# A change to a kernel

A Trainium2 kernel in raw Bass. Each change is traced through the code before it is run; then its result is given, and at the end why.

## The inputs

From the reference program:

~~~python
kernel_name = 'mk_gnn_preln_d1_gnn_r8_4cb004'
~~~

The reference program's inputs, by name, type and shape:

~~~text
x: float32 [6250, 96]
src: int32 [100000]
dst: int32 [100000]
edge_attr_4: float32 [100000, 4]
L0_gnn_W_node: float32 [96, 96]
L0_gnn_b_node: float32 [96]
L0_gnn_g_node: float32 [96]
L0_gnn_beta_node: float32 [96]
L0_gnn_W_edge: float32 [4, 96]
L0_gnn_b_edge: float32 [96]
L0_gnn_g_edge: float32 [96]
L0_gnn_beta_edge: float32 [96]
L0_gnn_W_msg: float32 [288, 96]
L0_gnn_b_msg: float32 [96]
L0_gnn_g_msg: float32 [96]
L0_gnn_beta_msg: float32 [96]
~~~

## The kernel

This version passes the check below. Parts that the changes do not touch are left out, as marked.

~~~python
import concourse.bass as bass
from concourse import mybir
from contextlib import ExitStack
N, E, C, EF = 6250, 100000, 96, 4
P = 128
TILE = P
TPG = 4
GROUP = TPG * TILE
NG = -(-E // GROUP)
NTILES = NG * TPG
LAST_EDGES = E - (NG - 1) * GROUP
LAST_TILES = -(-LAST_EDGES // TILE)
LAST_ROWS = LAST_EDGES - (LAST_TILES - 1) * TILE
EP = NG * GROUP
WIN = 96
NB = -(-(N + WIN) // P)
NP = NB * P
NQ = -(-NB // 4)
EPS = 1e-5
STACK = (("hi", "hi"), ("hi", "mid"), ("hi", "lo"), ("mid", "hi"), ("mid", "mid"), ("lo", "hi"))
EROWS = EF + 1
KROWS = len(STACK) * EROWS
TWIN = 30
REL_T, REL_G = KROWS, KROWS + 3
KX = KROWS + 6
ROWS, ROW_F = EP // 1024, 1024
ROW_LAST = E - (ROWS - 1) * ROW_F
SPLIT_F = EROWS * EP // P
OFF_N, OFF_F = 8, SPLIT_F // 8
REL_N = 2 * ROW_F // GROUP
BODY = 4
LOOPS = NG // BODY
RAW = 12
RING = 60
AHEAD = 3
IDX_W = NTILES
LN_CHUNK = 10
RAW_CHUNK = 2
NODE_CHUNK = -(-N // LOOPS)
GEN_WINS = -(-N // WIN)
M1 = C + 1
RAMP_AT = P
WN_AT = RAMP_AT + WIN
BM_AT = WN_AT + 4 * C
VEC_AT = BM_AT + C
HOT_AT = VEC_AT + 7
PACKED = HOT_AT + TWIN + WIN
P1_LOOPS = NG // 8
P1_TAIL = NG % 8 // 2
Q_LOOPS = 3
RAW_LOOPS = 3
P1_PEELED = Q_LOOPS + RAW_LOOPS
MLP_CHUNK = N // (P1_LOOPS + 1)
HW = WIN + C + 1
W_GATHER, W_SCALES, W_DIAG = (8, 4), 9, 2
def graph_layer(nc, x_rows, x_nodes, x_t, src_cols, dst_cols, dst_rows, row_bases, tile_bases, edge_rows, packed, w_edge,
                out_t):
    fp32, bf16, i32 = mybir.dt.float32, mybir.dt.bfloat16, mybir.dt.int32
    ALU, ACT, AX = mybir.AluOpType, mybir.ActivationFunctionType, mybir.AxisListType.X
    p_table = nc.dram_tensor("p_table", (NP, C), fp32, kind="Internal").ap()
    q_table = nc.dram_tensor("q_table", (NP, C), fp32, kind="Internal").ap()
    x_stack = nc.dram_tensor("x_stack", (KX, EP), bf16, kind="Internal").ap()
    with ExitStack() as ctx:
        def sb(name, shape, dt=fp32):
            return ctx.enter_context(nc.sbuf_tensor(name, shape, dt))
        def sem(name):
            return ctx.enter_context(nc.semaphore(name))
        ring = sb("ring", [P, RING * TPG * C])
        splits_at = RING * TPG * C - -(-3 * SPLIT_F // 2)
        node_at = splits_at - NB * C
        splits_slot, node_slot = splits_at // (TPG * C), node_at // (TPG * C)
        zn = ring[:, node_at:splits_at].rearrange("p (b c) -> p b c", c=C)
        raw = ring[:, 0:RAW * TPG * C].rearrange("p (b c) -> p b c", c=C)
        splits = ring[:, splits_at:splits_at + 3 * SPLIT_F // 2].bitcast(bf16).rearrange("p (s f) -> p s f", s=3)
        big_a = sb("big_a", [P, NP])
        h_t, agg = big_a[:, :], big_a[0:M1, :]
# ... lines 77 to 79 left out
        xs = sb("xs", [P, 4, 2 * GROUP], bf16)
        src_idx = sb("src_idx", [P, NTILES], i32)
        bases = sb("bases", [1, NG + NTILES], i32)
        row_base = sb("row_base", [ROWS, 10], i32)
        row_first = sb("row_first", [ROWS, 10])
        r_sb = sb("r_sb", [P, 2, 2 * GROUP])
        rel_sq = r_sb[0:ROWS, :, :]
        hm = sb("hm", [P, BODY, TPG, HW])
        rel_out = hm[:, :, :, :].rearrange("p j t w -> p (j t w)").bitcast(bf16)[0:ROWS, 0:6 * ROW_F].rearrange(
            "p (k f) -> p k f", k=6)
        w3q = sb("w3q", [P, BODY, TPG, C])
        dst_i = w3q[:, :, :, :].rearrange("p j t c -> p (j t c)").bitcast(i32)[0:ROWS, 0:ROW_F]
        hot_n = sb("hot_n", [P, 2, GROUP])
        zeros = sb("zeros", [P, NP // 10])
        gram = sb("gram", [M1, M1])
        gen_i = sb("gen_i", [P, TPG], i32)
        far4 = sb("far4", [P, TPG])
        edge_st = sb("edge_st", [C, NG, 6])
        node_st = sb("node_st", [C, P1_LOOPS + 1, 6])
        ln_buf = sb("ln_buf", [P, 2, 6 * (NB + RAW * TPG)])
        ln_st = ln_buf[:, 0, :].rearrange("p (b s) -> p b s", s=6)
        ln_w = ln_buf[:, 1, :].rearrange("p (s b) -> p s b", s=6)
        ident_b = sb("ident_b", [P, P], bf16)
        ones = sb("ones", [P, 1])
        pk = sb("pk", [P, PACKED])
        ident, ramp = pk[:, 0:P], pk[:, RAMP_AT:RAMP_AT + WIN]
        wn, w1, w2 = (pk[:, WN_AT + k * C:WN_AT + (k + 1) * C] for k in range(3))
        w3 = pk[0:C, WN_AT + 3 * C:WN_AT + 4 * C]
        bm_row, vec = pk[0:M1, BM_AT:BM_AT + C], pk[0:C, VEC_AT:VEC_AT + 7]
        we5 = sb("we5", [EROWS, M1])
        we_split = sb("we_split", [EROWS, 3, M1], bf16)
        we_stack = sb("we_stack", [P, P], bf16)
        hot_coef = sb("hot_coef", [P, WIN], bf16)
        sc = sb("sc", [C, 16])
        t_col = sb("t_col", [C, M1])
        fold = sb("fold", [C, M1])
        diag = sb("diag", [C, C])
        s_diag = sb("s_diag", [M1, C])
# ... lines 118 to 120 left out
        pa = ctx.enter_context(nc.psum_tensor("pa", [P, 2, 512], fp32))
        pb = ctx.enter_context(nc.psum_tensor("pb", [P, 2, 512], fp32))
        pc = ctx.enter_context(nc.psum_tensor("pc", [P, 2, 512], fp32))
        pd = ctx.enter_context(nc.psum_tensor("pd", [P, 2, 512], fp32))
        B_NODE, G_NODE, BT_NODE, G_EDGE, BT_EDGE, G_MSG, BT_MSG = range(7)
# ... lines 126 to 130 left out
        src_first = sem("src_first")
        src_in = sem("src_in")
        zeroed = sem("zeroed")
        h_zeroed = sem("h_zeroed")
# ... lines 135 to 144 left out
        ln_sqrt = sem("ln_sqrt")
        z_ready = sem("z_ready")
        z_turned = sem("z_turned")
        z_scales = sem("z_scales")
# ... lines 149 to 151 left out
        p_kept = sem("p_kept")
        p_stored = sem("p_stored")
        q_made = sem("q_made")
        q_kept = sem("q_kept")
# ... lines 156 to 159 left out
        split_step = sem("split_step")
        raw_done = [sem(f"raw_done{k}") for k in range(RAW // RAW_CHUNK)]
        agg_zeroed = sem("agg_zeroed")
        stack_stored = sem("stack_stored")
        we_ready = sem("we_ready")
        we_placed = sem("we_placed")
        bad_ready = sem("bad_ready")
        bad_counted = sem("bad_counted")
        flag_ready = sem("flag_ready")
        res_in = sem("res_in")
        sqrt_asked = sem("sqrt_asked")
        sqrt_done = sem("sqrt_done")
        shift_ready = sem("shift_ready")
        shift_made = sem("shift_made")
        p1_x = [sem(f"p1_x{k}") for k in range(4)]
        p1_lin = sem("p1_lin")
        p1_relu = sem("p1_relu")
        p1_stat = sem("p1_stat")
        main_ready = sem("main_ready")
        gather_done = [sem(f"gather_done{k}") for k in range(4)]
        gathered = sem("gathered")
        x_main = [sem(f"x_main{k}") for k in range(2)]
        q_in = [sem(f"q_in{k}") for k in range(4)]
        edge_lin = sem("edge_lin")
        edge_relu = sem("edge_relu")
        hot_lin = sem("hot_lin")
        hot_built = sem("hot_built")
        pre_summed = sem("pre_summed")
        pre_added = sem("pre_added")
        msg_relu = sem("msg_relu")
        win_summed = sem("win_summed")
        win_added = sem("win_added")
        gram_added = sem("gram_added")
        node_added = sem("node_added")
        gen_turn = sem("gen_turn")
        gen_x = sem("gen_x")
        gen_rows = sem("gen_rows")
# ... lines 197 to 214 left out
        N_LN = NB // LN_CHUNK
        N_RAW = RAW // RAW_CHUNK
        N_RAW_EARLY = N_RAW - Q_LOOPS
        def at(i, j):
            return i + j // BODY, j % BODY
        def num(i, j):
            return i * BODY + j
        def exists(i, j):
            return not isinstance(i, int) or 0 <= num(i, j) < NG
        def wait(eng, s, value):
            if not isinstance(value, int) or value > 0:
                eng.wait_ge(s, value)
        def tiles(i, j):
            return LAST_TILES if isinstance(i, int) and num(i, j) == NG - 1 else TPG
        def passes(eng, body):
            body(0)
            with eng.Fori(1, LOOPS - 1) as i:
                body(i)
            body(LOOPS - 1)
        assert MLP_CHUNK * (P1_LOOPS + 1) == N and NQ <= 4 * Q_LOOPS + 1
        assert RAW == 4 * RAW_LOOPS and N_RAW == N_RAW_EARLY + Q_LOOPS
        def p1_passes(eng, body, tail):
            for i in range(P1_PEELED):
                body(i)
            with eng.Fori(P1_PEELED, P1_LOOPS) as i:
                body(i)
            tail(P1_LOOPS)
        def p1_quads(i, k):
            if not isinstance(i, int) or i >= Q_LOOPS:
                return []
            u = 4 * i + k
            return [q for q in (u, u + 1) if q < NQ and (q == u or u == 4 * Q_LOOPS - 1)]
        def p1_raw_turn(i, k):
            return [NQ + 4 * (i - Q_LOOPS) + k] if isinstance(i, int) and Q_LOOPS <= i < P1_PEELED else []
        def p1_raw_table(i, k):
            return [q for t in p1_raw_turn(i, k) for q in (t - 1, t) if q >= NQ and (q < t or t == NQ + RAW - 1)]
        def p1_raw_ln(i):
            return [N_LN + N_RAW_EARLY + i] if isinstance(i, int) and i < Q_LOOPS else []
        def node_cols(i):
            return min(NODE_CHUNK, N - i * NODE_CHUNK) if isinstance(i, int) else NODE_CHUNK
        def quad(q):
            return min(4, NB - 4 * q) if q < NQ else TPG
        def rows_of(q):
            return zn[:, 4 * q:4 * q + quad(q), :] if q < NQ else raw[:, (q - NQ) * TPG:(q - NQ + 1) * TPG, :]
        def h_of(q):
            return h_t[:, 512 * q:512 * q + 128 * quad(q)] if q < NQ else hot_n[:, q % 2, :]
        def turned(q):
            return pb[0:C, q % 2, 0:128 * quad(q)] if q < NQ else pd[0:C, 1, :]
        def ln_blocks(c):
            if c < N_LN:
                return zn[:, c * LN_CHUNK:(c + 1) * LN_CHUNK, :], c * LN_CHUNK, LN_CHUNK
            k = (c - N_LN) * RAW_CHUNK * TPG
            return raw[:, k:k + RAW_CHUNK * TPG, :], NB + k, RAW_CHUNK * TPG
        def ln_quads(c):
            if c >= N_LN:
                return range(NQ + (c - N_LN) * RAW_CHUNK, NQ + (c - N_LN + 1) * RAW_CHUNK)
            return [q for q in range(NQ) if c * LN_CHUNK < 4 * q + quad(q) <= (c + 1) * LN_CHUNK]
        def ln_by_act(c):
            return LN_CHUNK // 2 if c < N_LN else 0
        def nodes(q):
            return min(512, N - 512 * q)
        def part_at(k):
            return pa[:, k % 2, :]
        def out_bank(q):
            return (pc, pb)[q % 4 // 2][0:C, q % 2, 0:nodes(q)]
        block = ctx.enter_context(nc.Block())
        @block.sync
        def _(sp):
            def stack_rows(k):
                rows = x_stack[k * EROWS:(k + 1) * EROWS, :].rearrange("r e -> (r e)")
                return rows.rearrange("(p f) -> p f", p=P)
            sp.dma_start(src_idx[:, 0:RAW * TPG], src_cols[:, 0:RAW * TPG]).then_inc(src_first, 16)
            for c in range(NB // LN_CHUNK):
                b0 = c * LN_CHUNK
# ... lines 289 to 292 left out
            sp.dma_start(edge_f, edge_rows).then_inc(edge_in, 16)
            for q in range(NQ):
                sp.wait_ge(p_kept, q + 1)
                sp.dma_start(p_table[512 * q:512 * q + 128 * quad(q), :].rearrange("(b p) c -> p b c", p=P),
                             zn[:, 4 * q:4 * q + quad(q), :]).then_inc(p_stored, 16)
            for s, name in enumerate(("hi", "mid", "lo")):
                sp.wait_ge(split_step, 2 * s + 1)
                for k, (part, _) in enumerate(STACK):
                    if part == name:
                        sp.dma_start(stack_rows(k), splits[:, s, :]).then_inc(stack_stored, 16)
            sp.wait_ge(stack_stored, 16 * len(STACK))
            sp.wait_ge(rel_ready, 1)
            for k in range(6):
                sp.dma_start(x_stack[KROWS + k:KROWS + k + 1, :].rearrange("r (p f) -> p (r f)", p=ROWS),
                             rel_out[:, k, :]).then_inc(rel_stored, 16)
            def load_p1(i, units=4):
                for k in range(units):
                    u = i * 4 + k
                    wait(sp, p1_lin, u - 3)
                    sp.dma_start(xs[0:KROWS, k, :], x_stack[0:KROWS, bass.ts(u, 2 * GROUP)]).then_inc(p1_x[k], 16)
                if isinstance(i, int) and 0 < i <= Q_LOOPS:
                    for q in [q for j in range(4) for q in p1_quads(i - 1, j)]:
                        sp.wait_ge(q_kept, q + 1)
                        sp.dma_start(q_table[512 * q:512 * q + 128 * quad(q), :].rearrange("(b p) c -> p b c", p=P),
                                     rows_of(q)).then_inc(q_stored, 16)
            for i in range(P1_PEELED + 1):
                load_p1(i)
            with sp.Fori(P1_PEELED + 1, P1_LOOPS) as i:
                load_p1(i)
            load_p1(P1_LOOPS, P1_TAIL)
            sp.wait_ge(node_made, P1_LOOPS + 1)
            sp.wait_ge(zeroed, 1)
            sp.dma_start(agg[0:C, :].rearrange("c (a b) -> c a b", b=NP // 10),
                         zeros[0:C, :].unsqueeze(1).to_broadcast([C, 10, NP // 10])).then_inc(agg_zeroed, 16)
            sp.dma_start(agg[C:M1, :].rearrange("c (a b) -> c a b", b=NP // 16),
                         zeros[C:M1, 0:NP // 16].unsqueeze(1).to_broadcast([1, 16, NP // 16])).then_inc(agg_zeroed, 16)
            def load_res(i):
                wait(sp, node_added, i)
                n = node_cols(i)
                sp.dma_start(res[:, 0:n], x_t[:, bass.ds(i * NODE_CHUNK, n)]).then_inc(res_in, 16)
            sp.wait_ge(p1_lin, NG // 2)
            sp.wait_ge(q_stored, 16 * NQ)
            sp.wait_ge(rel_stored, 16 * 6)
            sp.wait_ge(main_ready, 1)
            sp.wait_ge(flag_ready, 1)
            outside = sp.value_load(flag[0:1, 0:1], min_val=0, max_val=2 * P)
            with sp.If(outside < 1):
                for g in range(NG):
                    i, j = at(0, g)
                    if g % 2 == 0:
                        wait(sp, hot_lin, g - 2)
                        sp.dma_start(xs[0:KX, j // 2, :], x_stack[:, g * GROUP:(g + 2) * GROUP]).then_inc(
                            x_main[j // 2], 16)
                        _, at_node = nc.values_load_multi_w_load_instructions(
                            bases[0:1, NG + g * TPG:NG + (g + 2) * TPG], [mybir.EngineType.SP], min_val=0,
                            max_val=N - 1,
                            skip_runtime_bounds_check_because="a node of an edge, below N by the kind of input")
                    wait(sp, pre_summed, g - 3)
                    for t in range(tiles(0, g)):
                        sp.dma_start(w3q[M1:M1 + TWIN, j, t, :],
                                     q_table[bass.ds(at_node[g % 2 * TPG + t], TWIN), :]).then_inc(q_in[j], 16)
                    if j == BODY - 1:
                        load_res(i)
            with sp.Else():
                with sp.Fori(0, NG) as g:
                    sp.wait_ge(gen_turn, g + 1)
                    sp.dma_start(xs[0:KX, 0, 0:GROUP], x_stack[:, bass.ds(g * GROUP, GROUP)]).then_inc(gen_x, 16)
                    sp.dma_start(gen_i[:, :], dst_cols[:, bass.ds(g * TPG, TPG)]).then_inc(gen_dst, 16)
                    sp.dma_start(src_idx[:, 0:TPG], src_cols[:, bass.ds(g * TPG, TPG)]).then_inc(gen_dst, 16)
                passes(sp, load_res)
            for q in range(NQ):
                sp.wait_ge(out_ready, q + 1)
                sp.dma_start(out_t[:, 512 * q:512 * q + nodes(q)], node_t[:, 512 * q:512 * q + nodes(q)]).then_inc(
                    out_stored, 16)
            sp.wait_ge(out_stored, 16 * NQ)
        @block.gpsimd
        def _(pool):
            def gather(g, table, done):
                for t in range(tiles(0, g)):
                    tile = g * TPG + t
                    row_gather(tile % (RING * TPG), table, src_idx[:, tile:tile + 1], done)
            def row_gather(tile, table, idx, done):
                nc.gpsimd.indirect_dma_start(
                    out=ring[:, tile * C:(tile + 1) * C], out_offset=None, in_=table,
                    in_offset=bass.IndirectOffsetOnAxis(ap=idx, axis=0)).then_inc(done, 16)
            pool.wait_ge(src_first, 16)
            for g in range(RAW):
                gather(g, x_rows, raw_done[g // RAW_CHUNK])
            pool.sem_inc(gathered, RAW)
            pool.wait_ge(src_in, 16)
            pool.wait_ge(p_stored, 16 * NQ)
            pool.wait_ge(flag_ready, 1)
            outside = pool.value_load(flag[0:1, 0:1], min_val=0, max_val=2 * P)
            with pool.If(outside < 1):
                for g in range(RAW, NG + AHEAD):
                    if g < NG:
                        if g == node_slot:
                            pool.wait_ge(q_stored, 16 * NQ)
                        if g == splits_slot:
                            pool.wait_ge(stack_stored, 16 * len(STACK))
                        wait(pool, pre_added, g + 1 - RING)
                        gather(g, p_table, gather_done[g % 4])
                    h = g - AHEAD
                    if h >= RAW:
                        pool.wait_ge(gather_done[h % 4], 64 * ((h - RAW) // 4) + 16 * tiles(0, h))
                        pool.sem_inc(gathered, 1)
            with pool.Else():
                pool.wait_ge(q_stored, 16 * NQ)
                pool.wait_ge(p_kept, NQ + RAW)
                with pool.Fori(0, NG) as g:
                    pool.wait_ge(gen_turn, g + 1)
                    pool.wait_ge(gen_dst, g * 32 + 32)
                    pool.sem_inc(gen_claimed, 1)
                    for t in range(TPG):
                        row_gather(t, p_table, src_idx[:, t:t + 1], gen_rows)
                        row_gather(TPG + t, q_table, gen_i[:, t:t + 1], gen_rows)
        @block.scalar
        def _(act):
            act.dma_start(src_idx[:, RAW * TPG:NTILES], src_cols[:, RAW * TPG:NTILES]).then_inc(src_in, 16)
            act.dma_start(pk[:, :], packed).then_inc(consts_in, 16)
            act.dma_start(we5[:, :], w_edge).then_inc(we_in, 16)
# ... lines 414 to 416 left out
            def keep_h(q):
                act.wait_ge(z_turned, q + 1)
                nc.scalar.activation(h_of(q)[0:C, :], turned(q), ACT.Relu).then_inc(h_kept, 1)
            def keep_p(q):
                act.wait_ge(p_made, q + 1)
                nc.scalar.copy(rows_of(q).rearrange("p b c -> p (b c)"), pc[:, q % 2, 0:C * quad(q)]).then_inc(p_kept, 1)
            def split(s):
                act.wait_ge(split_step, 2 * s) if s else act.wait_ge(edge_in, 16)
                nc.scalar.copy(splits[:, s, :], edge_f).then_inc(split_step, 1)
            def keep_quads(c):
                for q in ln_quads(c):
                    keep_h(q)
                    if q > 0:
                        keep_p(q - 1)
                if q == NQ - 1:
                    keep_p(q)
            def ln_root(c):
                _, b0, n = ln_blocks(c)
                act.wait_ge(ln_var, c + 1)
                nc.scalar.sqrt(ln_w[:, 3, b0:b0 + n], ln_w[:, 2, b0:b0 + n]).then_inc(ln_sqrt, 1)
            ln_root(0)
            for c in range(N_LN):
                rows, b0, n = ln_blocks(c)
                act.wait_ge(z_scales, c + 1)
                for b in range(ln_by_act(c)):
                    last = nc.scalar.activation(rows[:, b, :], rows[:, b, :], ACT.Identity,
                                                bias=ln_shift[:, b0 + b:b0 + b + 1],
                                                scale=ln_rstd[:, b0 + b:b0 + b + 1])
                last.then_inc(z_by_act, 1)
                if c + 1 < N_LN:
                    ln_root(c + 1)
                if c > 0:
                    keep_quads(c - 1)
                if c == N_LN - 2:
                    split(0)
                if c == N_LN - 1:
# ... lines 453 to 464 left out
            for c in range(N_LN, N_LN + N_RAW_EARLY):
                ln_root(c)
            act.wait_ge(p_stored, 16 * NQ)
            act.wait_ge(split_step, 5)
            def p1_unit(i, k):
# ... lines 470 to 481 left out
                for q in p1_quads(i, k):
                    act.wait_ge(q_made, q + 1)
                    nc.scalar.copy(rows_of(q).rearrange("p b c -> p (b c)"),
                                   pc[:, q % 2, 0:C * quad(q)]).then_inc(q_kept, 1)
            def p1_body(i, units=4):
                for k in range(units):
                    p1_unit(i, k)
                act.wait_ge(node_made, i + 1)
                nc.scalar.activation(node_t[:, bass.ds(i * MLP_CHUNK, MLP_CHUNK)], pd[0:C, 0, 0:MLP_CHUNK], ACT.Relu,
                                     bias=vec[:, B_NODE:B_NODE + 1]).then_inc(node_relu, 1)
            p1_passes(act, p1_body, lambda i: p1_body(i, P1_TAIL))
            act.wait_ge(sqrt_asked, 1)
            nc.scalar.sqrt(sc[:, 4:6], sc[:, 2:4]).then_inc(sqrt_done, 1)
            act.wait_ge(flag_ready, 1)
            outside = act.value_load(flag[0:1, 0:1], min_val=0, max_val=2 * P)
            act.wait_ge(main_ready, 1)
            with act.If(outside < 1):
                def keep_edges(i, j):
                    i, j = at(i, j)
                    if not exists(i, j):
                        return
                    g, n = num(i, j), tiles(i, j) * TILE
                    act.wait_ge(edge_lin, g + 1)
                    wait(act, pre_summed, g - 1)
                    nc.scalar.activation(r_sb[:, j % 2, 0:n], pa[:, j % 2, 0:n], ACT.Relu).then_inc(edge_relu, 1)
                def keep_messages(i, j):
                    i, j = at(i, j)
                    if not exists(i, j):
                        return
                    g, n = num(i, j), tiles(i, j)
                    wait(act, win_summed, g - 3)
                    act.wait_ge(pre_added, g + 1)
                    nc.scalar.activation(hm[:, j, 0:n, WIN:WIN + C],
                                         pc[:, j % 2, 0:n * C].rearrange("p (t c) -> p t c", c=C),
                                         ACT.Relu).then_inc(msg_relu, 1)
                keep_edges(0, 0)
                keep_edges(0, 1)
                keep_messages(0, 0)
                def fast(i):
                    for j in range(BODY):
                        keep_edges(i, j + 2)
                        keep_messages(i, j + 1)
                passes(act, fast)
            with act.Else():
                with act.Fori(0, NG) as g:
                    act.wait_ge(gen_lin, g + 1)
                    nc.scalar.activation(r_sb[0:M1, 0, 0:GROUP], pa[0:M1, 0, :], ACT.Relu).then_inc(gen_relu, 1)
                    act.wait_ge(gen_pre, g + 1)
                    nc.scalar.activation(hm[:, 0, :, WIN:WIN + C],
                                         pc[:, 0, 0:TPG * C].rearrange("p (t c) -> p t c", c=C),
                                         ACT.Relu).then_inc(gen_msg, 1)
            act.wait_ge(sqrt_asked, 2)
            nc.scalar.sqrt(sc[:, 12:13], sc[:, 11:12]).then_inc(sqrt_done, 1)
        @block.tensor
        def _(pe):
            pe.wait_ge(consts_in, 16)
            def turn(q):
                chunk = max(c for c in range(N_LN + N_RAW) if q in ln_quads(c))
                pe.wait_ge(z_ready, chunk + 1)
                if ln_by_act(chunk):
                    pe.wait_ge(z_by_act, chunk + 1)
                wait(pe, h_kept, q - 1 if q < NQ else q)
                for b in range(quad(q)):
                    last = nc.tensor.transpose(turned(q)[:, 128 * b:128 * b + 128], rows_of(q)[:, b, :], ident[:, :])
                last.then_inc(z_turned, 1)
            def table(q, w, made):
                for b in range(quad(q)):
                    last = nc.tensor.matmul(pc[:, q % 2, C * b:C * b + C], h_of(q)[:, 128 * b:128 * b + 128], w[:, :],
                                            start=True, stop=True)
                last.then_inc(made, 1)
            turn(0)
            pe.wait_ge(h_zeroed, 16)
            for q in range(NQ):
                if q + 1 < NQ:
                    turn(q + 1)
                pe.wait_ge(h_kept, q + 1)
                wait(pe, p_kept, q - 1)
                table(q, w1, p_made)
            pe.wait_ge(p_kept, NQ)
            def place(k, part):
                wait(pe, part_off, k - 1)
                nc.tensor.matmul(part_at(k)[0:part.shape[0], 0:part.shape[1]],
                                 ident_b[0:part.shape[0], 0:part.shape[0]], part, start=True,
                                 stop=True).then_inc(part_placed, 1)
# ... lines 566 to 577 left out
            pe.wait_ge(part_off, 2 * OFF_N + REL_N)
            pe.wait_ge(we_placed, 16 * len(STACK))
            def p1_unit(i, k):
                u = i * 4 + k
# ... lines 582 to 589 left out
                for q in p1_raw_table(i, k):
                    pe.wait_ge(h_kept, q + 1)
                    pe.wait_ge(p_kept, q - 1)
                    pe.wait_ge(q_kept, NQ)
                    table(q, w1, p_made)
                for q in p1_quads(i, k):
                    wait(pe, q_kept, q - 1)
                    table(q, w2, q_made)
            def p1_body(i, units=4):
                for k in range(units):
                    p1_unit(i, k)
                wait(pe, node_relu, i)
                nc.tensor.matmul(pd[0:C, 0, 0:MLP_CHUNK], wn, h_t[:, bass.ds(i * MLP_CHUNK, MLP_CHUNK)],
                                 start=True, stop=True).then_inc(node_made, 1)
# ... lines 604 to 606 left out
            def keep_clock(n):
                for _ in range(n):
                    nc.tensor.matmul(pa[:, 1, :], ident_b[:, :], xs[:, 1, 0:GROUP], start=True, stop=True)
# ... lines 610 to 612 left out
            with pe.If(outside < 1):
# ... lines 614 to 631 left out
                def products(i, j):
                    i, j = at(i, j)
                    if not exists(i, j):
                        return
                    g, n = num(i, j), tiles(i, j)
                    pe.wait_ge(edge_relu, g + 1)
                    pe.wait_ge(q_in[j], i * (16 * TPG) + 16 * n)
                    wait(pe, msg_relu, g - 1)
                    for t in range(n):
                        last = nc.tensor.matmul(pc[:, j % 2, t * C:(t + 1) * C], r_sb[:, j % 2, t * TILE:(t + 1) * TILE],
                                                w3q[:, j, t, :], start=True, stop=True)
                    last.then_inc(pre_summed, 1)
                def window_sum(i, j):
                    g, n = num(i, j), tiles(i, j)
                    pe.wait_ge(msg_relu, g + 1)
                    wait(pe, win_added, g - 1)
                    pe.wait_ge(hot_built, g + 1)
                    for t in range(n):
                        last = nc.tensor.matmul(pd[0:M1, j % 2, 0:HW], hm[:, j, t, WIN:HW], hm[:, j, t, :],
                                                start=(t == 0), stop=(t == n - 1))
                    last.then_inc(win_summed, 1)
                edges(0, 0)
                edges(0, 1)
                products(0, 0)
                def fast(i):
                    for j in range(BODY):
                        edges(i, j + 2)
                        products(i, j + 1)
                        if isinstance(i, int) and num(i, j) >= NG - 2:
                            keep_clock(W_GATHER[num(i, j) - (NG - 2)])
                        window_sum(i, j)
# ... lines 663 to 696 left out
        def _(dve):
            steps = [0]
            def link(ins):
                steps[0] += 1
                ins.then_inc(dve_step, 1)
                dve.wait_ge(dve_step, steps[0])
            V = nc.vector
# ... lines 704 to 712 left out
            def ln_stats(c):
# ... lines 714 to 716 left out
                else:
                    dve.wait_ge(raw_done[c - N_LN], 16 * RAW_CHUNK * TPG)
                for b in range(n):
                    last = V.bn_stats(ln_st[:, b0 + b, :], rows[:, b, :])
# ... lines 721 to 726 left out
                link(V.scalar_tensor_tensor(w[:, 1, :], w[:, 0, :], C / 4.0, w[:, 1, :], ALU.mult, ALU.add))
                V.tensor_scalar(w[:, 2, :], w[:, 1, :], 1.0 / C, EPS, ALU.mult, ALU.add).then_inc(ln_var, 1)
                V.tensor_scalar(w[:, 4, :], w[:, 4, :], 0.5, None, ALU.mult)
            def ln_apply(c):
                rows, b0, n = ln_blocks(c)
                cols = slice(b0, b0 + n)
                dve.wait_ge(ln_sqrt, c + 1)
                link(V.reciprocal(ln_rstd[:, cols], ln_rstd[:, cols]))
                if ln_by_act(c):
                    V.scalar_tensor_tensor(ln_shift[:, cols], ln_mean[:, cols], -1.0, ln_rstd[:, cols], ALU.mult,
                                           ALU.mult).then_inc(z_scales, 1)
                for b in range(ln_by_act(c), n):
                    last = V.tensor_scalar(rows[:, b, :], rows[:, b, :], ln_mean[:, b0 + b:b0 + b + 1],
                                           ln_rstd[:, b0 + b:b0 + b + 1], ALU.subtract, ALU.mult)
                last.then_inc(z_ready, 1)
            def take_off(s):
                for k in range(OFF_N):
                    n = s * (OFF_N + REL_N) + k
                    part = edge_f[:, k * OFF_F:(k + 1) * OFF_F]
                    dve.wait_ge(part_placed, n + 1)
                    V.tensor_tensor(part, part, part_at(n)[:, 0:OFF_F], ALU.subtract).then_inc(part_off, 1)
                dve.wait_ge(part_off, n + 1)
                dve.sem_inc(split_step, 1)
# ... lines 750 to 799 left out
            def p1_body(i, units=4):
# ... lines 801 to 813 left out
                dve.wait_ge(node_relu, i + 1)
                V.bn_stats(node_st[:, bass.ds(i, 1), :].rearrange("c a s -> c (a s)"),
                           node_t[:, bass.ds(i * MLP_CHUNK, MLP_CHUNK)]).then_inc(node_stat, 1)
            p1_passes(dve, p1_body, lambda i: p1_body(i, P1_TAIL))
            dve.wait_ge(node_stat, P1_LOOPS + 1)
            V.bn_aggr(sc[:, 6:8], node_st[:, :, :].rearrange("c q s -> c (q s)"))
            dve.wait_ge(p1_stat, NG // 2)
            link(V.bn_aggr(sc[:, 0:2], edge_st[:, :, :].rearrange("c g s -> c (g s)")))
            V.tensor_scalar(sc[:, 2:3], sc[:, 1:2], EPS, None, ALU.add)
            V.tensor_scalar(sc[:, 3:4], sc[:, 7:8], EPS, None, ALU.add).then_inc(sqrt_asked, 1)
            dve.wait_ge(sqrt_done, 1)
            link(V.reciprocal(sc[:, 4:6], sc[:, 4:6]))
            V.tensor_tensor(sc[:, 8:9], sc[:, 4:5], vec[:, G_EDGE:G_EDGE + 1], ALU.mult)
            link(V.tensor_tensor(sc[:, 10:11], sc[:, 5:6], vec[:, G_NODE:G_NODE + 1], ALU.mult))
            V.tensor_scalar(w3q[0:C, :, :, :].rearrange("p j t c -> p (j t) c"),
                            w3.unsqueeze(1).to_broadcast([C, BODY * TPG, C]), sc[:, 8:9], None, ALU.mult)
            V.tensor_tensor(sc[:, 9:10], sc[:, 0:1], sc[:, 8:9], ALU.mult)
            link(V.tensor_tensor(sc[:, 13:14], sc[:, 6:7], sc[:, 10:11], ALU.mult))
# ... lines 832 to 837 left out
            V.memset(hm[:, :, :, HW - 1:HW], 1.0)
            dve.wait_ge(p_kept, NQ + RAW)
            dve.wait_ge(shift_made, 1)
            V.tensor_tensor(w3q[C:M1, :, :, :].rearrange("p j t c -> p (j t) c"),
                            pd[C:M1, 0, 0:C].unsqueeze(1).to_broadcast([1, BODY * TPG, C]),
                            bm_row[C:M1, :].unsqueeze(1).to_broadcast([1, BODY * TPG, C]),
                            ALU.add).then_inc(main_ready, 1)
            def add_node(i):
                n = node_cols(i)
                part = node_t[:, bass.ds(i * NODE_CHUNK, n)]
                dve.wait_ge(res_in, i * 16 + 16)
                V.scalar_tensor_tensor(part, part, sc[:, 10:11], res[:, 0:n], ALU.mult,
                                       ALU.add).then_inc(node_added, 1)
            outside = dve.value_load(flag[0:1, 0:1], min_val=0, max_val=2 * P)
            with dve.If(outside < 1):
                def build_hot(i, j):
                    i, j = at(i, j)
                    if not exists(i, j):
                        return
                    g, n = num(i, j), tiles(i, j)
                    dve.wait_ge(hot_lin, g + 1)
                    wait(dve, win_summed, g - 3)
                    V.tensor_scalar(hm[:, j, 0:n, 0:WIN], pb[:, j % 2, 0:n * WIN].rearrange("p (t w) -> p t w", w=WIN),
                                    0.0, None, ALU.max).then_inc(hot_built, 1)
                def add_gathered(i, j):
                    i, j = at(i, j)
                    if not exists(i, j):
                        return
                    g, n = num(i, j), tiles(i, j) * C
                    dve.wait_ge(pre_summed, g + 1)
                    dve.wait_ge(gathered, g + 1)
                    V.tensor_tensor(pc[:, j % 2, 0:n], pc[:, j % 2, 0:n],
                                    ring[:, bass.ds((g % RING) * (TPG * C), n)], ALU.add).then_inc(pre_added, 1)
                def add_sums(i, j, base):
                    g, n = num(i, j), tiles(i, j)
                    dve.wait_ge(win_summed, g + 1)
                    wait(dve, gram_added, g)
                    V.tensor_tensor(gram[:, :], gram[:, :], pd[0:M1, j % 2, WIN:HW], ALU.add).then_inc(gram_added, 1)
                    wait(dve, win_added, g)
                    V.tensor_tensor(agg[:, bass.ds(base, WIN)], agg[:, bass.ds(base, WIN)], pd[0:M1, j % 2, 0:WIN],
                                    ALU.add).then_inc(win_added, 1)
                for j in range(2):
                    build_hot(0, j)
                add_gathered(0, 0)
                def fast(i):
                    for j in range(BODY):
                        base = dve.value_load(bases[0:1, bass.ds(num(i, j), 1)], min_val=0, max_val=N - 1)
                        build_hot(i, j + 2)
                        add_gathered(i, j + 1)
                        add_sums(i, j, base)
                        if j == 1:
                            add_node(i)
                passes(dve, fast)
                dve.wait_ge(gram_added, NG)
                dve.wait_ge(win_added, NG)
                dve.sem_inc(messages_done, 1)
            with dve.Else():
                dve.wait_ge(src_in, 16)
                dve.sem_inc(gen_turn, 1)
                with dve.Fori(0, NG) as g:
                    dve.wait_ge(gen_dst, g * 32 + 32)
                    V.tensor_copy(far4[:, :], gen_i[:, :]).then_inc(gen_step, 1)
                    dve.wait_ge(gen_sum, g + 1)
                    dve.wait_ge(gen_rows, g * (32 * TPG) + 32 * TPG)
                    per = GEN_WINS * 2 + 3
                    V.tensor_tensor(pc[:, 0, 0:TPG * C], pc[:, 0, 0:TPG * C], ring[:, 0:TPG * C],
                                    ALU.add).then_inc(gen_step, 1)
                    dve.wait_ge(gen_step, g * per + 2)
                    V.tensor_tensor(pc[:, 0, 0:TPG * C], pc[:, 0, 0:TPG * C], ring[:, TPG * C:2 * TPG * C],
                                    ALU.add).then_inc(gen_pre, 1)
                    dve.wait_ge(gen_gram, g + 1)
                    V.tensor_tensor(gram[:, :], gram[:, :], pd[0:M1, 1, 0:M1], ALU.add).then_inc(gen_step, 1)
                    with dve.Fori(0, GEN_WINS) as w:
                        V.tensor_tensor(hm[:, 0, :, 0:WIN], far4[:, :].unsqueeze(2).to_broadcast([P, TPG, WIN]),
                                        ramp[:, :].unsqueeze(1).to_broadcast([P, TPG, WIN]),
                                        ALU.is_equal).then_inc(gen_hot, 1)
                        dve.wait_ge(gen_win, g * GEN_WINS + w + 1)
                        V.tensor_scalar(far4[:, :], far4[:, :], -float(WIN), None, ALU.add).then_inc(gen_step, 1)
                        V.tensor_tensor(agg[:, bass.ds(w * WIN, WIN)], agg[:, bass.ds(w * WIN, WIN)],
                                        pd[0:M1, 0, 0:WIN], ALU.add).then_inc(gen_step, 1)
                        dve.wait_ge(gen_step, g * per + w * 2 + 5)
                    V.memset(flag[0:1, 0:1], 0).then_inc(gen_turn, 1)
                dve.wait_ge(gen_turn, NG + 1)
                passes(dve, add_node)
                dve.sem_inc(messages_done, 1)
            link(V.tensor_tensor(diag[:, :], gram[0:C, 0:C], ident[0:C, 0:C], ALU.mult))
            link(V.tensor_reduce(sc[:, 1:2], diag[:, :], AX, ALU.add))
            V.tensor_scalar(sc[:, 0:1], gram[0:C, C:M1], 1.0 / E, None, ALU.mult)
            link(V.tensor_scalar(sc[:, 1:2], sc[:, 1:2], 1.0 / E, None, ALU.mult))
            link(V.tensor_tensor(sc[:, 2:3], sc[:, 0:1], sc[:, 0:1], ALU.mult))
            link(V.tensor_tensor(sc[:, 3:4], sc[:, 1:2], sc[:, 2:3], ALU.subtract))
            V.tensor_scalar(sc[:, 11:12], sc[:, 3:4], 0.0, EPS, ALU.max, ALU.add).then_inc(sqrt_asked, 1)
            dve.wait_ge(sqrt_done, 2)
            link(V.reciprocal(sc[:, 12:13], sc[:, 12:13]))
# ... lines 932 to 937 left out
            V.tensor_copy(s_diag[:, :], pa[0:M1, 0, 0:C]).then_inc(diag_kept, 1)
            dve.wait_ge(node_added, LOOPS)
            for q in range(NQ):
                dve.wait_ge(out_made, q + 1)
                part = node_t[:, 512 * q:512 * q + nodes(q)]
                V.scalar_tensor_tensor(part, out_bank(q), sc[:, 14:15], part, ALU.add,
                                       ALU.add).then_inc(out_ready, 1)
def kernel(**inputs):
    import numpy as _np
# ... lines 947 to 963 left out
    rows = _np.zeros((EROWS, EP), ea.dtype)
# ... lines 965 to 1000 left out
    for name in list(arrays):
        a = arrays["in_" + name] = _np.ascontiguousarray(arrays.pop(name))
        args.append(nc.dram_tensor("in_" + name, a.shape, _mybir.dt.from_np(a.dtype), kind="ExternalInput").ap())
    args.append(nc.dram_tensor("out_t", (C, N), _mybir.dt.float32, kind="ExternalOutput").ap())
# ... lines 1005 to 1008 left out
~~~

## The check

Each version is built for the chip and then run in the instruction-level simulator with its race detector on. The run must end, and the outputs must be finite and agree with the reference within bounds. A version can fail by a data race, a semaphore race, a deadlock, NaN or inf, wrong values, a read of memory that it has not written, or a refusal by the build. The simulator fills memory that was never written with NaN and refuses most reads of bytes that still belong to an earlier tile.

## Change 1, to the kernel above

~~~diff
--- before.py
+++ after.py
@@ -51,6 +51,11 @@
 RAW_LOOPS = 3
 P1_PEELED = Q_LOOPS + RAW_LOOPS
 MLP_CHUNK = N // (P1_LOOPS + 1)
+FAR = tuple(range(NG - BODY - 2, NG - BODY))
+FAR_T = len(FAR) * TPG
+FAR_BY_ACT = 88
+BACKLOG = 110
+FAR_P1 = 9 * (P1_LOOPS - P1_PEELED - 1)
 HW = WIN + C + 1
 W_GATHER, W_SCALES, W_DIAG = (8, 4), 9, 2
 def graph_layer(nc, x_rows, x_nodes, x_t, src_cols, dst_cols, dst_rows, row_bases, tile_bases, edge_rows, packed, w_edge,
@@ -99,6 +104,7 @@
         ln_buf = sb("ln_buf", [P, 2, 6 * (NB + RAW * TPG)])
         ln_st = ln_buf[:, 0, :].rearrange("p (b s) -> p b s", s=6)
         ln_w = ln_buf[:, 1, :].rearrange("p (s b) -> p s b", s=6)
+        far = ln_buf[:, :, :].rearrange("p a f -> p (a f)")[:, 0:FAR_T * C]
         ident_b = sb("ident_b", [P, P], bf16)
         ones = sb("ones", [P, 1])
         pk = sb("pk", [P, PACKED])
@@ -178,6 +184,7 @@
         main_ready = sem("main_ready")
         gather_done = [sem(f"gather_done{k}") for k in range(4)]
         gathered = sem("gathered")
+        far_in = [sem(f"far_in{k}") for k in range(len(FAR))]
         x_main = [sem(f"x_main{k}") for k in range(2)]
         q_in = [sem(f"q_in{k}") for k in range(4)]
         edge_lin = sem("edge_lin")
@@ -228,8 +235,9 @@
             return LAST_TILES if isinstance(i, int) and num(i, j) == NG - 1 else TPG
         def passes(eng, body):
             body(0)
-            with eng.Fori(1, LOOPS - 1) as i:
+            with eng.Fori(1, LOOPS - 2) as i:
                 body(i)
+            body(LOOPS - 2)
             body(LOOPS - 1)
         assert MLP_CHUNK * (P1_LOOPS + 1) == N and NQ <= 4 * Q_LOOPS + 1
         assert RAW == 4 * RAW_LOOPS and N_RAW == N_RAW_EARLY + Q_LOOPS
@@ -239,6 +247,19 @@
             with eng.Fori(P1_PEELED, P1_LOOPS) as i:
                 body(i)
             tail(P1_LOOPS)
+        def far_before(g):
+            return sum(f <= g for f in FAR) if isinstance(g, int) else 0
+        def far_part(g, first, rows, early):
+            def due(h):
+                late = (rows - first - early * BACKLOG) * (h - BACKLOG) // (FAR[0] - BODY - BACKLOG)
+                return first + (early * h if h <= BACKLOG else early * BACKLOG + late)
+            return range(due(g), due(g + 1)) if g < FAR[0] - BODY else ()
+        def far_indices(engine, p):
+            at_tile = FAR[0] * TPG
+            _, at_node = nc.values_load_multi_w_load_instructions(
+                src_idx[p:p + 1, at_tile:at_tile + FAR_T], [engine], min_val=0, max_val=N,
+                skip_runtime_bounds_check_because="a node of an edge, below N by the kind of input")
+            return at_node
         def p1_quads(i, k):
             if not isinstance(i, int) or i >= Q_LOOPS:
                 return []
@@ -315,10 +336,24 @@
                         sp.wait_ge(q_kept, q + 1)
                         sp.dma_start(q_table[512 * q:512 * q + 128 * quad(q), :].rearrange("(b p) c -> p b c", p=P),
                                      rows_of(q)).then_inc(q_stored, 16)
+            def load_far(n):
+                nonlocal far_nodes
+                p, t = FAR_BY_ACT + n // FAR_T, n % FAR_T
+                if t == 0:
+                    far_nodes = far_indices(mybir.EngineType.SP, p)
+                sp.dma_start(far[p:p + 1, t * C:(t + 1) * C], p_table[bass.ds(far_nodes[t], 1), :]).then_inc(
+                    far_in[t // TPG], 16)
+            far_nodes = None
             for i in range(P1_PEELED + 1):
                 load_p1(i)
-            with sp.Fori(P1_PEELED + 1, P1_LOOPS) as i:
+            sp.wait_ge(src_in, 16)
+            sp.wait_ge(p_stored, 16 * NQ)
+            sp.wait_ge(z_ready, N_LN + N_RAW)
+            for i in range(P1_PEELED + 1, P1_LOOPS):
                 load_p1(i)
+                for n in range(FAR_P1):
+                    if n // 9 == i - P1_PEELED - 1:
+                        load_far(n)
             load_p1(P1_LOOPS, P1_TAIL)
             sp.wait_ge(node_made, P1_LOOPS + 1)
             sp.wait_ge(zeroed, 1)
@@ -351,9 +386,13 @@
                     for t in range(tiles(0, g)):
                         sp.dma_start(w3q[M1:M1 + TWIN, j, t, :],
                                      q_table[bass.ds(at_node[g % 2 * TPG + t], TWIN), :]).then_inc(q_in[j], 16)
+                    for n in far_part(g, FAR_P1, (P - FAR_BY_ACT) * FAR_T, 0):
+                        load_far(n)
                     if j == BODY - 1:
                         load_res(i)
             with sp.Else():
+                for k in range(len(FAR)):
+                    sp.wait_ge(far_in[k], 16 * sum(n % FAR_T // TPG == k for n in range(FAR_P1)))
                 with sp.Fori(0, NG) as g:
                     sp.wait_ge(gen_turn, g + 1)
                     sp.dma_start(xs[0:KX, 0, 0:GROUP], x_stack[:, bass.ds(g * GROUP, GROUP)]).then_inc(gen_x, 16)
@@ -384,17 +423,19 @@
             pool.wait_ge(flag_ready, 1)
             outside = pool.value_load(flag[0:1, 0:1], min_val=0, max_val=2 * P)
             with pool.If(outside < 1):
-                for g in range(RAW, NG + AHEAD):
-                    if g < NG:
+                by_pool = [g for g in range(RAW, NG) if g not in FAR]
+                for n in range(len(by_pool) + AHEAD):
+                    if n < len(by_pool):
+                        g = by_pool[n]
                         if g == node_slot:
                             pool.wait_ge(q_stored, 16 * NQ)
                         if g == splits_slot:
                             pool.wait_ge(stack_stored, 16 * len(STACK))
                         wait(pool, pre_added, g + 1 - RING)
-                        gather(g, p_table, gather_done[g % 4])
-                    h = g - AHEAD
-                    if h >= RAW:
-                        pool.wait_ge(gather_done[h % 4], 64 * ((h - RAW) // 4) + 16 * tiles(0, h))
+                        gather(g, p_table, gather_done[n % 4])
+                    m = n - AHEAD
+                    if m >= 0:
+                        pool.wait_ge(gather_done[m % 4], 64 * (m // 4) + 16 * tiles(0, by_pool[m]))
                         pool.sem_inc(gathered, 1)
             with pool.Else():
                 pool.wait_ge(q_stored, 16 * NQ)
@@ -517,11 +558,20 @@
                 keep_edges(0, 0)
                 keep_edges(0, 1)
                 keep_messages(0, 0)
-                def fast(i):
-                    for j in range(BODY):
-                        keep_edges(i, j + 2)
-                        keep_messages(i, j + 1)
-                passes(act, fast)
+                def load_far(n):
+                    nonlocal far_nodes
+                    p, t = n // FAR_T, n % FAR_T
+                    if t == 0:
+                        far_nodes = far_indices(mybir.EngineType.Activation, p)
+                    act.dma_start(far[p:p + 1, t * C:(t + 1) * C], p_table[bass.ds(far_nodes[t], 1), :]).then_inc(
+                        far_in[t // TPG], 16)
+                far_nodes = None
+                act.wait_ge(src_in, 16)
+                for g in range(NG):
+                    keep_edges(0, g + 2)
+                    keep_messages(0, g + 1)
+                    for n in far_part(g, 0, FAR_BY_ACT * FAR_T, 2):
+                        load_far(n)
             with act.Else():
                 with act.Fori(0, NG) as g:
                     act.wait_ge(gen_lin, g + 1)
@@ -865,9 +915,13 @@
                         return
                     g, n = num(i, j), tiles(i, j) * C
                     dve.wait_ge(pre_summed, g + 1)
-                    dve.wait_ge(gathered, g + 1)
-                    V.tensor_tensor(pc[:, j % 2, 0:n], pc[:, j % 2, 0:n],
-                                    ring[:, bass.ds((g % RING) * (TPG * C), n)], ALU.add).then_inc(pre_added, 1)
+                    if isinstance(g, int) and g in FAR:
+                        dve.wait_ge(far_in[g - FAR[0]], 16 * P * TPG)
+                        rows = far[:, (g - FAR[0]) * (TPG * C):(g - FAR[0] + 1) * (TPG * C)]
+                    else:
+                        dve.wait_ge(gathered, g + 1 - far_before(g))
+                        rows = ring[:, bass.ds((g % RING) * (TPG * C), n)]
+                    V.tensor_tensor(pc[:, j % 2, 0:n], pc[:, j % 2, 0:n], rows, ALU.add).then_inc(pre_added, 1)
                 def add_sums(i, j, base):
                     g, n = num(i, j), tiles(i, j)
                     dve.wait_ge(win_summed, g + 1)
~~~

### Trace

1. Hunks in order.
   - Constants `FAR`, `FAR_T`, `FAR_BY_ACT`, `BACKLOG`, `FAR_P1` are added.
   - `far` is a view over `ln_buf`.
   - Two semaphores `far_in` are added.
   - `passes` peels `LOOPS - 2`, for every user.
   - Helpers `far_before`, `far_part`, `far_indices` are added.
   - SP: the p1 loop is unrolled, with three waits and far loads. More far loads sit in the main loop, and the Else gets waits.
   - Pool: skips `FAR` and renumbers `gather_done`.
   - ACT: the fast loop is unrolled and issues far loads.
   - DVE: `add_gathered` reads `far` for two groups.

2. Constants. NG = ceil(100000/512) = 196, LOOPS = 49 and FAR = (190, 191), so FAR_T = 8. P1_LOOPS = 24, P1_TAIL = 2 and P1_PEELED = 6, so FAR_P1 = 9*17 = 153. NB = 50, NQ = 13, N_LN = 5 and N_RAW = 6.

3. Which bytes does `far` take? `ln_buf` has 2*6*98 = 1176 fp32 per partition, and `far` takes the first 768. That is all of `ln_st` (588), then 180 of `ln_w`: its row 0 (98) and 82 elements of row 1. The view stays inside the buffer, and SBUF does not grow.

4. Can a far write meet a late layer-norm access? SP waits `sp.wait_ge(z_ready, N_LN + N_RAW)`, that is 11. Each `ln_apply` adds one by `last.then_inc(z_ready, 1)`, and there are chunks 0 to 10. Chunk 10 is the last statistics chunk, and its apply waits `ln_sqrt` for 11. ACT issues that root after its own Identity activations that read `ln_shift` and `ln_rstd`. DVE's writes and reads of `ln_st` and rows 0 and 1 come before `ln_var`, on a queue the Trainium skill's PSUM page calls strict FIFO. So all uses come before z_ready 11, whichever rows the unprinted scale views name. The ACT far writes start behind `act.wait_ge(main_ready, 1)`, which DVE gives after p1.

5. Can SP's wait for z_ready 11 stall p1? `p1_raw_ln` places chunks 8, 9 and 10 in passes 0, 1 and 2. SP has already issued `load_p1` for 0 to 6 before it waits. Chunk 10 needs `raw_done[5]`, which Pool's gathers give at the start without SP's later loads. `src_in` comes from ACT's first DMA. `p_stored` is SP's own earlier work, 16*13. No cycle follows. p1_body and p1_unit are partly left out; nothing printed makes pass 2 need load 7.

6. Unrolled p1 loads. i runs 7 to 23, then the tail at 24. `wait(sp, p1_lin, u - 3)` becomes an integer with the same values. At i = 7 the far loads are n = 0..8; at i = 23 they are n = 144..152. Partition is 88 + n//8, so 88 to 107. n = 0 has t = 0, so `far_nodes` is loaded before its first use; at n = 8 it is reloaded.

7. Does SP's main part join up? due(h) is 153 up to h = 110, then 153 + 167*(h-110)//76. due(186) = 320. Its first item, n = 153, has t = 1 and p = 107, so it uses the registers loaded at n = 152, outside the If. The name still holds those values, and the unconditional load precedes the branch on the same sequencer. Keeping registers live beside `at_node` rests on the builder, which gives no printed reason to fail: sixteen node values plus `outside`.

8. ACT's share: due(h) = 2h up to 110, then 220 + 484*(h-110)//76, reaching 704 at 186. 704 = 88*8 covers partitions 0 to 87. SP covers 88 to 127. Every partition of `far` gets eight rows exactly once, so there is no NaN hole and no double write.

9. Counts on `far_in[k]`: per partition four tiles each, so 128*4*16 = 8192. DVE waits `16 * P * TPG` = 8192, the whole total. Two queues increment it with many DMAs in flight. The Trainium skill's DMA page warns that an intermediate value proves nothing, yet the full sum can be met only when all have landed. In the Else, SP waits its 153 loads' exact total per k, and ACT issues none there.

10. Are the rows right? Index comes from `src_idx[p, 760 + t]`, and the group 190 + t//4 reads columns (g-190)*384 onward. This equals what the indirect gather with `src_idx[:, tile:tile+1]` delivered. `p_table` has 6400 rows, above the bound N. ACT waited `p_stored` before p1 and SP waits it too; both wait `src_in`. The register reads start at arbitrary partitions such as 107; the Trainium skill does not say of a restriction on sequencer loads, and the partition is part of an SBUF address.

11. Pool. `by_pool` has 184 - 2 = 182 entries. gather n uses `gather_done[n % 4]`; the wait for m asks 64*(m//4) + 16*tiles. The shortened group 195 (160 edges, two tiles) is m = 181, last overall, so earlier entries are 64 each. Gather m+4 is issued only after the wait for m, so no early completions fill the count. node_slot = 12360//384 = 32 and splits_slot = 44 are both in `by_pool`, so their waits remain. Ring slots 10 and 11 are simply unused at the end.

12. DVE thresholds. g = 189: `gathered` >= 190, and Pool gives 12 + 178 = 190 after group 189. g = 192: 193 - 2 = 191, Pool 12 + 179 = 191. g = 195: 194 = 12 + 182. The Fori ends at i = 46, whose `add_gathered(i, 4)` is g = 188, so symbolic trips never meet FAR. Body 47 handles 189 to 192 with integers. Operands are one PSUM and one SBUF tensor, as with the ring; legal.

13. Other users of `passes`: DVE's `add_node` and SP's Else `load_res` at i = 47 get node_cols = min(128, 234) = 128. PE's clock condition needs num >= 194, false in body 47. `edges` is partly left out, but it takes an integer i elsewhere.

14. ACT unrolled: g = 0 gives edges 2 and messages 1; g = 195 gives neither, since `exists` refuses 197 and 196. Order and waits match the old loop. Could far loads deadlock? ACT at g = 185 needs `pre_summed` 186 and `pre_added` 187; SP at 185 needs `pre_summed` 182. All precede DVE's stop at 190, so both reach their last far load.

15. Forecast. No fault follows from the printed lines. The riskiest access is SP's far write into `ln_buf` during p1, closed by the wait for z_ready 11; next is the register set carried over the branch, resting on the builder. The version should pass.

Verdict before the run: it passes the check (chance of passing: 86 in 100).

### Result

The version passed the check. It also gave the right result on a Trainium2 chip.

## Why change 1 passed

A near version deadlocked:

~~~text
DeadlockException: Deadlock detected!
simulate(): machine quiescent with 7 timeline(s) still parked — deadlock:
  Core 0: DVE waits for ACT, ACT waits for DVE.
  The program has branches, so an instruction said to be still to come may never run.
  Core 0: DVE is stuck at I-20283 (TensorTensor, kernel.py:924): far_in0 (Sem170) is 8144 and must be >= 8192. ACT I-18121 (DMACopy, kernel.py:566) would add 16, but comes 2 instructions after I-18116, where ACT is stuck; 2 more instructions would add to it.
[cut]
~~~

From that version to this one:

~~~diff
--- before.py
+++ after.py
@@ -252,7 +252,7 @@
         def far_part(g, first, rows, early):
             def due(h):
-                late = (rows - first - early * BACKLOG) * (h - BACKLOG) // (FAR[0] - BACKLOG)
+                late = (rows - first - early * BACKLOG) * (h - BACKLOG) // (FAR[0] - BODY - BACKLOG)
                 return first + (early * h if h <= BACKLOG else early * BACKLOG + late)
-            return range(due(g), due(g + 1)) if g < FAR[0] else ()
+            return range(due(g), due(g + 1)) if g < FAR[0] - BODY else ()
         def far_indices(engine, p):
             at_tile = FAR[0] * TPG
~~~

The riskiest place is the cycle between ACT's far loads and DVE's add. DVE takes group 190 only after `dve.wait_ge(far_in[g - FAR[0]], 16 * P * TPG)`, 8192. ACT issues its far loads of turn g after `keep_messages(0, g + 1)`, which waits `pre_added` to reach g + 2. A load in turn 189 would stand behind `pre_added` 191, the very add that needs it.

`if g < FAR[0] - BODY else ()` ends the loads at turn 185, behind `pre_added` 187, and the divisor 76 makes `due(186)` exactly 704.

The near version spread them to turn 189 with divisor 80: `due(189)` is 220 + 484*79//80 = 697, so loads 697 to 703 were left for that turn. Three of them (t = 1, 2, 3) add to `far_in0`: 8192 - 48 = 8144, the value in the message, with one ACT DMACopy and 2 more still to come. The message names the ACT and DVE cycle. That ACT's own wait is the one on `pre_added` is read from the code.

The rule comes from the code: an engine's stream stops at a wait, so a load that a consumer needs must be issued before any wait that the consumer can meet only after it has that load.

The trace in hindsight. The forecast was right, though step 15 ranked two other places as the riskier ones. Step 14 decided it: ACT's last far load, at g = 185, stands behind `pre_summed` 186 and `pre_added` 187, and SP's behind `pre_summed` 182, all ahead of DVE's stop at 190. Steps 8 and 9 supply the exact total of 704 plus 320 loads, 8192 per semaphore. Step 5 rests partly on the left-out p1_body and p1_unit, step 13 on `edges`, and step 4 on the left-out calls that issue chunk 10's root and apply. The open doubts of steps 7 and 10, registers held across the branch and index reads from partitions such as 107, are settled for this kernel by the build, the simulator and the run on the chip.

To carry over. When loads for a later group are spread over the turns of an engine that also waits on the consumer's progress, compute the last turn that issues one and check that every wait ahead of it can be met before the consumer first needs the loads.
